# A change to a kernel

A Trainium2 kernel in raw Bass. Each change is traced through the code before it is run; then its result is given, and at the end why.

## The inputs

From the reference program:

~~~python
kernel_name = 'mk_dlrm_tower_d1_rec_r8_851d7a'
~~~

The reference program's inputs, by name, type and shape:

~~~text
dense_ctx: float32 [2048, 16]
ids: int32 [2048, 40]
tbl_0: float32 [1000, 64]
tbl_1: float32 [12500, 64]
tbl_2: float32 [1250, 64]
tbl_3: float32 [1250, 64]
tbl_4: float32 [125000, 64]
tbl_5: float32 [12500, 64]
tbl_6: float32 [12500, 64]
tbl_7: float32 [1000, 64]
tbl_8: float32 [125000, 64]
tbl_9: float32 [12500, 64]
tbl_10: float32 [1000, 64]
tbl_11: float32 [1000, 64]
tbl_12: float32 [1000, 64]
tbl_13: float32 [125000, 64]
tbl_14: float32 [1000, 64]
tbl_15: float32 [1250, 64]
tbl_16: float32 [1250, 64]
tbl_17: float32 [12500, 64]
tbl_18: float32 [1000, 64]
tbl_19: float32 [1250, 64]
tbl_20: float32 [1000, 64]
tbl_21: float32 [1000, 64]
tbl_22: float32 [1250, 64]
tbl_23: float32 [12500, 64]
tbl_24: float32 [1250, 64]
tbl_25: float32 [12500, 64]
tbl_26: float32 [12500, 64]
tbl_27: float32 [1000, 64]
tbl_28: float32 [1250, 64]
tbl_29: float32 [1000, 64]
tbl_30: float32 [1000, 64]
tbl_31: float32 [1000, 64]
tbl_32: float32 [1000, 64]
tbl_33: float32 [1000, 64]
tbl_34: float32 [1000, 64]
tbl_35: float32 [1000, 64]
tbl_36: float32 [1000, 64]
tbl_37: float32 [1000, 64]
tbl_38: float32 [1000, 64]
tbl_39: float32 [1000, 64]
W_top1: float32 [796, 512]
b_top1: float32 [512]
W_top2: float32 [512, 256]
b_top2: float32 [256]
W_top3: float32 [256, 1]
L0_rec_param: float32 [64, 780, 64]
~~~

## The kernel

This version passes the check below.

~~~python
from contextlib import ExitStack
from itertools import product
import concourse.bass as bass
import numpy as np
from concourse import mybir
F32 = mybir.dt.float32
I32 = mybir.dt.int32
ALU = mybir.AluOpType
ACT = mybir.ActivationFunctionType
AX = mybir.AxisListType
P = 128
FIELDS = 40
E = 64
B = 2048
CH = 512
NCH = B // CH
BT = CH // P
DENSE = 16
H1, H2 = 512, 256
DUOS = FIELDS // 2
ROWS = 8
ROW_DUOS = ROWS // 2
HALVES = 2
SECOND = 14
KEPT = HALVES * ROW_DUOS
BATCH = 4
SAMPLES = []
for _m in range(ROW_DUOS, DUOS):
    SAMPLES.append((_m, 0))
    if _m >= SECOND:
        SAMPLES.append((_m, 1))
FIELD_UNITS = []
for _m in range(1, DUOS):
    _from = ROW_DUOS * sum(1 for _x, _h in SAMPLES if _x == _m)
    FIELD_UNITS += [("full", _m, _k) for _k in range(_from, _m)]
    if _m % 2:
        FIELD_UNITS.append(("diag", _m - 1, _m))
NF = len(FIELD_UNITS) // BATCH
NS = len(SAMPLES)
DVE_SUMS = [1, 4, 7, 9, 12, 15, 18, 20]
ACT_SUMS = [i for i in range(NS) if i not in DVE_SUMS]
BATCHES = []
for _j in range(NF):
    BATCHES.append(("fields", _j))
    while _j and sum(1 for x, _ in BATCHES if x == "samples") * (NF - 2) < NS * _j - NS:
        BATCHES.append(("samples", sum(1 for x, _ in BATCHES if x == "samples")))
NB = len(BATCHES)
NU = BATCH * NB
AT = {x: n for n, x in enumerate(BATCHES)}
assert NU == 200 and NF * BATCH == len(FIELD_UNITS)
QUADS = BATCH // 2
SLOTS = 16
GROUP_BATCHES = SLOTS // QUADS
FGROUPS = -(-NF // GROUP_BATCHES)
SGROUPS = -(-NS * 2 * ROWS // P)
PER_GROUP = P // (2 * ROWS)
GROUPS = [("fields", 0), ("samples", 0), ("fields", 1), ("samples", 1), ("fields", 2), ("samples", 2), ("fields", 3)]
NG = len(GROUPS)
GROUP_NO = {x: n for n, x in enumerate(GROUPS)}
assert NG == FGROUPS + SGROUPS
DENSE_ROW = 2 * (NF * QUADS - (FGROUPS - 1) * SLOTS)
assert DENSE_ROW + DENSE <= 32
SUM_PLACES = 2
RING = 3
PROD = 6
DPROD = 5
APROD = 6
SLACK = 1
LAYER_BATCHES = (9, 14, 19, 24, 29, 35, 41)
RAW = 4
STAGE = 4
ZS = 9
TURN = 10
LEAD = 12
FLIGHT = 4
HASTY = 80
AHEAD = 1
FIRST = {0: 0}
LAST = {}
for _b, (_kind, _x) in enumerate(BATCHES):
    for _i in range(BATCH):
        _u = BATCH * _b + _i
        _used = FIELD_UNITS[BATCH * _x + _i][1:] if _kind == "fields" else SAMPLES[_x][:1]
        for _d in _used:
            LAST[_d] = _u
        for _d in range(max(_used) + 1):
            FIRST.setdefault(_d, _u)
SUM_AT = {}
for _c in range(NCH):
    for _b, (_kind, _x) in enumerate(BATCHES):
        if _kind == "fields" and (_c, _x) != (NCH - 1, NF - 1):
            _next = BATCHES[(_b + 1) % NB][0]
            SUM_AT[NU * _c + BATCH * _b + (6 if _next == "samples" else 5)] = (_c, _x)
def apart(at):
    return not any(at - 4 <= x <= at for x in SUM_AT)
AUX_AT = {}
DUO_AT = {}
_at = -TURN
_early = min(FIRST[_d] - TURN * _d for _d in range(DUOS)) - LEAD
for _c in range(NCH):
    for _d in range(DUOS):
        _at = max(0, min(max(_at + TURN - 1, NU * _c + TURN * _d + _early), NU * _c + FIRST[_d]))
        DUO_AT[_c, _d] = _at
        if _at < NU * _c + FIRST[_d] - 4:
            DUO_AT[_c, _d] = next((_at + u for u in (0, 1, -1, 2, -2, 3) if apart(_at + u)), _at)
        AUX_AT.setdefault(DUO_AT[_c, _d], []).append(("duo", _c, _d))
def clear(at):
    return not any(at - 5 < x < at + 4 for x in AUX_AT)
LAYERS = [("h1", 0), ("h1", 1), ("h1", 2), ("h1", 3), ("h2", 0), ("h2", 1), ("y", 0)]
for _c in range(NCH - 1):
    for _b, (_x, _n) in zip(LAYER_BATCHES, LAYERS):
        _at = NU * (_c + 1) + BATCH * _b
        AUX_AT[next((u for u in range(_at, _at + 12) if clear(u)), _at)] = [(_x, _c, _n)]
REDUCE_AT = {}
ROOM = {"h1": 5, "h2": 3}
_waiting = []
for _n in range(NCH * NU):
    _c, _u = divmod(_n, NU)
    _kind, _x = BATCHES[_u // BATCH]
    if _kind == "samples" and _x in DVE_SUMS:
        _waiting.append((_c, _x, _u % BATCH))
    _room = (_n in SUM_AT) + sum(ROOM.get(x[0], 0) for x in AUX_AT.get(_n + 1, ()))
    if _n == NCH * NU - 1 or len(_waiting) == DPROD:
        _room = max(_room, len(_waiting) if _n == NCH * NU - 1 else 1)
    for _ in range(min(_room, len(_waiting))):
        REDUCE_AT.setdefault(_n, []).append(_waiting.pop(0))
ACT_AT = {}
_at = 0
for _c in range(NCH):
    for _i in ACT_SUMS:
        for _t in range(BATCH):
            _at = max(_at + 3, 4 * (NB * _c + AT["samples", _i] + 1) + 2 * _t + SLACK)
            ACT_AT.setdefault(_at // 4, []).append((_c, _i, _t))
_last = {}
for _n, _sums in ACT_AT.items():
    for _c, _i, _t in _sums:
        _last[_c, _i // PER_GROUP] = max(_last.get((_c, _i // PER_GROUP), 0), BATCH * _n + 6)
for _n, _sums in REDUCE_AT.items():
    for _c, _i, _t in _sums:
        _last[_c, _i // PER_GROUP] = max(_last.get((_c, _i // PER_GROUP), 0), _n + 4)
for _c, _g in sorted(_last):
    if (_c, _g) != (NCH - 1, SGROUPS - 1):
        _at = _last[_c, _g]
        AUX_AT[next((u for u in range(_at, _at + 12) if clear(u)), _at)] = [("turn", _c, _g)]
AUX = [x for at in sorted(AUX_AT) for x in AUX_AT[at]]
AUX_NO = {x: n for n, x in enumerate(AUX)}
PLACE = {}
FREED = {}
_until = []
for _c in range(NCH):
    for _d in range(0, DUOS, 2):
        _free = [n for n, last in enumerate(_until) if last + RING + 1 < DUO_AT[_c, _d]]
        _n = _free[0] if _free else len(_until)
        FREED[_c, _d] = _until[_n] if _free else None
        _until[_n : _n + 1] = [NU * _c + max(LAST[_d], LAST[_d + 1])]
        PLACE[_c, _d], PLACE[_c, _d + 1] = 2 * _n, 2 * _n + 1
PLACES = 2 * len(_until)
def pair_index(r, c):
    return r * (2 * FIELDS - 1 - r) // 2 + c - r - 1
def fm_mlp_kernel(nc, dense_t, ids_t, tables, param_b, W1g, b1t, W2t, b2t, W3t, out):
    out_v = out.rearrange("(a n) o -> a (n o)", n=CH)
    with ExitStack() as ctx:
        def sb(name, shape, dt=F32):
            return ctx.enter_context(nc.sbuf_tensor(name, shape, dt))
        def sem(name):
            return ctx.enter_context(nc.semaphore(name))
        ident = sb("ident", [P, P])
        sel = sb("sel", [P, 62])
        idx = sb("idx", [P, NCH, FIELDS, BT], I32)
        kept = sb("kept", [P, 2, HALVES, BT, ROW_DUOS * P])
        stage = sb("stage", [P, STAGE, BT, P])
        emb = sb("emb", [P, PLACES, CH])
        raw = sb("raw", [P, RAW, BATCH * P])
        prod = sb("prod", [P, PROD, 2, CH])
        act_prod = sb("act_prod", [P, APROD, 2, CH])
        dve_prod = sb("dve_prod", [P, DPROD, 2, CH])
        sums = sb("sums", [P, BT, SUM_PLACES * P])
        z = sb("z", [P, ZS, CH])
        W1 = sb("W1", [P, NG, H1])
        W2 = sb("W2", [P, H1 // P, H2])
        W3 = sb("W3", [P, H2 // P])
        b1 = sb("b1", [P, H1 // P])
        b2 = sb("b2", [P, H2 // P])
        h1 = sb("h1", [P, H1 // P, CH])
        h2 = sb("h2", [P, H2 // P, CH])
        y_out = h1[0:1, 0, :]
        ring = ctx.enter_context(nc.psum_tensor("ring", [P, RING, 2, CH], F32))
        z_ps = ctx.enter_context(nc.psum_tensor("z_ps", [P, CH], F32))
        aux = ctx.enter_context(nc.psum_tensor("aux", [P, CH], F32))
        first_idx_loaded = sem("first_idx_loaded")
        idx_loaded = sem("idx_loaded")
        consts_loaded = sem("consts_loaded")
        consts_made = sem("consts_made")
        ident_zero = sem("ident_zero")
        sel_zero = sem("sel_zero")
        sums_zero = sem("sums_zero")
        pool_waited = sem("pool_waited")
        kept_gathered = [[sem(f"kept_gathered{i}_{j}") for j in range(KEPT)] for i in range(2)]
        stage_gathered = [sem(f"stage_gathered{i}") for i in range(STAGE)]
        raw_loaded = [sem(f"raw_loaded{i}") for i in range(RAW)]
        unit_ready = sem("unit_ready")
        prod_done = sem("prod_done")
        act_reduced = sem("act_reduced")
        dve_reduced = sem("dve_reduced")
        group_summed = sem("group_summed")
        z_saved = sem("z_saved")
        dense_loaded = sem("dense_loaded")
        aux_ready = sem("aux_ready")
        aux_saved = sem("aux_saved")
        tail_ready = sem("tail_ready")
        tail_saved = sem("tail_saved")
        stored = sem("stored")
        def staged(c, d):
            if d < KEPT:
                at = P * (d % ROW_DUOS)
                return kept[:, c % 2, d // ROW_DUOS, :, at : at + P], kept_gathered[c % 2][d], c // 2
            n = (DUOS - KEPT) * c + d - KEPT
            return stage[:, n % STAGE, :, :], stage_gathered[n % STAGE], n // STAGE
        def z_place(c, kind, g):
            return (NG * c + GROUP_NO[kind, g]) % ZS
        def z_tenant(c, kind, g):
            return (NG * c + GROUP_NO[kind, g] - ZS) // NG
        def sampled(c, i, t):
            by = DVE_SUMS if i in DVE_SUMS else ACT_SUMS
            return BT * (len(by) * c + by.index(i)) + t
        def group_end(c, by, g):
            return BT * (len(by) * c + sum(1 for i in by if i < PER_GROUP * (g + 1)))
        def sums_place(c, g):
            return P * ((SGROUPS * c + g) % SUM_PLACES)
        def sums_of(c, i):
            at = sums_place(c, i // PER_GROUP) + 2 * ROWS * (i % PER_GROUP)
            return slice(at, at + 2 * ROWS)
        def sums_tenant(c, i):
            return divmod(SGROUPS * c + i // PER_GROUP - SUM_PLACES, SGROUPS)
        block = ctx.enter_context(nc.Block())
        @block.sync
        def _(sp):
            def load_weights(n):
                if n >= RAW:
                    sp.wait_ge(unit_ready, BATCH * (n - RAW + 1))
                sp.dma_start(raw[:, n % RAW, :], param_b[n % NB]).then_inc(raw_loaded[n % RAW], 16)
            def load_dense(c):
                sp.wait_ge(z_saved, FGROUPS * (c + 1))
                sp.dma_start(
                    z[DENSE_ROW : DENSE_ROW + DENSE, z_place(c, "fields", FGROUPS - 1), :],
                    dense_t[:, CH * c : CH * c + CH],
                ).then_inc(dense_loaded, 16)
            sp.dma_start(idx[:, 0, :, :], ids_t[:, 0, :, :]).then_inc(first_idx_loaded, 16)
            for n in range(2):
                load_weights(n)
            sp.dma_start(idx[:, 1:, :, :], ids_t[:, 1:, :, :]).then_inc(idx_loaded, 16)
            for n in range(2, RAW):
                load_weights(n)
            sp.dma_start(b1[:], b1t).then_inc(consts_loaded, 16)
            sp.dma_start(b2[:], b2t).then_inc(consts_loaded, 16)
            sp.dma_start(W3[:], W3t).then_inc(consts_loaded, 16)
            sp.dma_start(W1[:], W1g).then_inc(consts_loaded, 16)
            sp.dma_start(W2[:], W2t).then_inc(consts_loaded, 16)
            for n in range(RAW, NCH * NB):
                load_weights(n)
                if n >= NB and n % NB == RAW + 1:
                    load_dense(n // NB - 1)
            load_dense(NCH - 1)
        @block.gpsimd
        def _(pool):
            pool.memset(ident[:], 0.0).then_inc(ident_zero, 1)
            pool.wait_ge(ident_zero, 1)
            pool.affine_select(
                out=ident[:], in_=ident[:], compare_op=ALU.not_equal, fill=1.0, base=0, pattern=[[-1, P]],
                channel_multiplier=1,
            ).then_inc(consts_made, 1)
            pool.wait_ge(first_idx_loaded, 16)
            pool.sem_inc(pool_waited, 1)
            for n in range(NCH * DUOS):
                c, d = divmod(n, DUOS)
                to, landed, times = staged(c, d)
                if n == DUOS:
                    pool.wait_ge(idx_loaded, 16)
                if d < KEPT:
                    if c >= 2:
                        pool.wait_ge(prod_done, NU * (c - 2) + BATCH * (AT["samples", NS - 1] + 1))
                else:
                    at = (DUOS - KEPT) * c + d - KEPT - STAGE
                    if at >= 0:
                        at = divmod(at, DUOS - KEPT)
                        pool.wait_ge(aux_ready, AUX_NO["duo", at[0], at[1] + KEPT] + 1)
                for i, (f, t) in enumerate(product((2 * d, 2 * d + 1), range(BT))):
                    if n and i == (AHEAD if n < HASTY else 0):
                        _, landed_last, times_last = staged((n - 1) // DUOS, (n - 1) % DUOS)
                        pool.wait_ge(landed_last, 16 * 2 * BT * (times_last + 1))
                        pool.sem_inc(pool_waited, 1)
                    if i == FLIGHT and n >= HASTY:
                        pool.wait_ge(landed, 16 * (2 * BT * times + FLIGHT))
                        pool.sem_inc(pool_waited, 1)
                    pool.indirect_dma_start(
                        to[:, t, E * (f % 2) : E * (f % 2) + E], None, tables[f],
                        bass.IndirectOffsetOnAxis(ap=idx[:, c, f, t : t + 1], axis=0),
                    ).then_inc(landed, 16)
        @block.scalar
        def _(act):
            def save_aux(kind, c, n):
                act.wait_ge(aux_ready, AUX_NO[kind, c, n] + 1)
                if kind == "duo":
                    if n % 2 == 0 and FREED[c, n] is not None:
                        act.wait_ge(prod_done, FREED[c, n] + 1)
                    act.activation(emb[:, PLACE[c, n], :], aux[:], ACT.Copy).then_inc(aux_saved, 1)
                elif kind == "turn":
                    if z_tenant(c, "samples", n) >= 0:
                        act.wait_ge(aux_ready, AUX_NO["h1", z_tenant(c, "samples", n), H1 // P - 1] + 1)
                    act.activation(z[:, z_place(c, "samples", n), :], aux[:], ACT.Copy).then_inc(aux_saved, 1)
                elif kind == "h1":
                    if (c, n) == (0, 0):
                        act.wait_ge(consts_loaded, 16 * 5)
                    elif n == 0:
                        act.wait_ge(stored, 16 * c)
                    act.activation(h1[:, n, :], aux[:], ACT.Relu, bias=b1[:, n : n + 1]).then_inc(aux_saved, 1)
                elif kind == "h2":
                    act.activation(h2[:, n, :], aux[:], ACT.Relu, bias=b2[:, n : n + 1]).then_inc(aux_saved, 1)
                else:
                    act.activation(y_out, aux[0:1, :], ACT.Copy).then_inc(aux_saved, 1)
                    act.wait_ge(aux_saved, AUX_NO[kind, c, n] + 1)
                    act.dma_start(out_v[c : c + 1, :], y_out).then_inc(stored, 16)
            def save_z(c, g):
                act.wait_ge(group_summed, FGROUPS * c + g + 1)
                if z_tenant(c, "fields", g) >= 0:
                    act.wait_ge(aux_ready, AUX_NO["h1", z_tenant(c, "fields", g), H1 // P - 1] + 1)
                act.activation(z[:, z_place(c, "fields", g), :], z_ps[:], ACT.Copy).then_inc(z_saved, 1)
            def reduce(c, i, t):
                tenant = sums_tenant(c, i)
                if tenant[0] < 0:
                    act.wait_ge(sums_zero, 1)
                else:
                    act.wait_ge(aux_ready, AUX_NO["turn", tenant[0], tenant[1]] + 1)
                act.wait_ge(prod_done, NU * c + BATCH * AT["samples", i] + t + 1)
                for j in range(2 * ROWS):
                    at = E * (j % ROWS)
                    part = act_prod[:, sampled(c, i, t) % APROD, j // ROWS, at : at + E]
                    at = sums_of(c, i).start + j
                    op = act.activation(part, part, ACT.Copy, accum_out=sums[:, t, at : at + 1])
                op.then_inc(act_reduced, 1)
            for n in range(NCH * NB):
                for x in ACT_AT.get(n, ()):
                    reduce(*x)
                for u in range(BATCH * n, BATCH * n + BATCH):
                    for kind, c, i in AUX_AT.get(u, ()):
                        save_aux(kind, c, i)
                    if u in SUM_AT:
                        c, j = SUM_AT[u]
                        if j % GROUP_BATCHES == GROUP_BATCHES - 1 or j == NF - 1:
                            save_z(c, j // GROUP_BATCHES)
            last = NCH - 1
            for n in range(NCH * NB, max(ACT_AT) + 1):
                for x in ACT_AT.get(n, ()):
                    reduce(*x)
            save_z(last, FGROUPS - 1)
            act.wait_ge(tail_ready, 1)
            act.wait_ge(stored, 16 * last)
            act.activation(z[:, z_place(last, "samples", SGROUPS - 1), :], aux[:], ACT.Copy).then_inc(tail_saved, 1)
            for m in range(H1 // P):
                act.wait_ge(tail_ready, 1 + m + 1)
                act.activation(h1[:, m, :], ring[:, m // 2, m % 2, :], ACT.Relu, bias=b1[:, m : m + 1]).then_inc(
                    tail_saved, 1
                )
            for m in range(H2 // P):
                act.wait_ge(tail_ready, 1 + H1 // P + m + 1)
                act.activation(h2[:, m, :], ring[:, 2, m, :], ACT.Relu, bias=b2[:, m : m + 1]).then_inc(tail_saved, 1)
            act.wait_ge(tail_ready, 1 + H1 // P + H2 // P + 1)
            act.activation(y_out, aux[0:1, :], ACT.Copy).then_inc(tail_saved, 1)
            act.wait_ge(tail_saved, 1 + H1 // P + H2 // P + 1)
            act.dma_start(out_v[last : last + 1, :], y_out).then_inc(stored, 16)
            act.wait_ge(stored, 16 * NCH)
        @block.vector
        def _(dve):
            def reduce(c, i, t):
                tenant = sums_tenant(c, i)
                if tenant[0] < 0:
                    dve.wait_ge(sums_zero, 1)
                else:
                    dve.wait_ge(aux_ready, AUX_NO["turn", tenant[0], tenant[1]] + 1)
                dve.wait_ge(prod_done, NU * c + BATCH * AT["samples", i] + t + 1)
                made = dve_prod[:, sampled(c, i, t) % DPROD, :, :].rearrange("p a (j e) -> p (a j) e", e=E)
                dve.tensor_reduce(sums[:, t, sums_of(c, i)], made, AX.X, ALU.add).then_inc(dve_reduced, 1)
            dve.memset(sums[:], 0.0).then_inc(sums_zero, 1)
            dve.memset(sel[:], 0.0).then_inc(sel_zero, 1)
            dve.wait_ge(sel_zero, 1)
            dve.memset(sel[0:E, 30:31], 1.0).then_inc(consts_made, 1)
            dve.memset(sel[E:P, 31:32], 1.0).then_inc(consts_made, 1)
            for n in range(NCH * NU):
                c, u = divmod(n, NU)
                kind, x = BATCHES[u // BATCH]
                t = u % BATCH
                dve.wait_ge(unit_ready, n + 1)
                if kind == "fields":
                    shape, m, k = FIELD_UNITS[BATCH * x + t]
                    if shape == "full":
                        by = emb[:, PLACE[c, k] : PLACE[c, k] + 1, :].to_broadcast([P, 2, CH])
                    else:
                        by = emb[:, PLACE[c, m] : PLACE[c, m] + 2, :]
                    to = prod[:, (BATCH * (NF * c + x) + t) % PROD, :, :]
                else:
                    by = kept[:, c % 2, SAMPLES[x][1], t : t + 1, :].to_broadcast([P, 2, CH])
                    made = sampled(c, x, t)
                    if x in ACT_SUMS:
                        if made >= APROD:
                            dve.wait_ge(act_reduced, made - APROD + 1)
                        to = act_prod[:, made % APROD, :, :]
                    else:
                        if made >= DPROD:
                            dve.wait_ge(dve_reduced, made - DPROD + 1)
                        to = dve_prod[:, made % DPROD, :, :]
                dve.tensor_tensor(to, ring[:, n % RING, :, :], by, ALU.mult).then_inc(prod_done, 1)
                for x in REDUCE_AT.get(n, ()):
                    reduce(*x)
        @block.tensor
        def _(pe):
            pe.wait_ge(consts_made, 3)
            def layer1(to, c, m, groups):
                for g in groups:
                    mm = pe.matmul(
                        to, W1[:, g, P * m : P * m + P], z[:, (NG * c + g) % ZS, :], start=(g == 0), stop=(g == NG - 1)
                    )
                return mm
            def layer2(to, m, groups):
                for g in groups:
                    mm = pe.matmul(
                        to, W2[:, g, P * m : P * m + P], h1[:, g, :], start=(g == 0), stop=(g == H1 // P - 1)
                    )
                return mm
            def layer3(to):
                for g in range(H2 // P):
                    mm = pe.matmul(to, W3[:, g : g + 1], h2[:, g, :], start=(g == 0), stop=(g == H2 // P - 1))
                return mm
            def turn_sums(c, g):
                pe.wait_ge(act_reduced, group_end(c, ACT_SUMS, g))
                pe.wait_ge(dve_reduced, group_end(c, DVE_SUMS, g))
                for t in range(BT):
                    mm = pe.transpose(aux[:, P * t : P * t + P], sums[:, t, sums_place(c, g) : sums_place(c, g) + P], ident[:])
                return mm
            def spare_bank(kind, c, n):
                no = AUX_NO[kind, c, n]
                if no:
                    pe.wait_ge(aux_saved, no)
                if kind == "duo":
                    source, landed, times = staged(c, n)
                    pe.wait_ge(landed, 16 * 2 * BT * (times + 1))
                    for t in range(BT):
                        mm = pe.transpose(aux[:, P * t : P * t + P], source[:, t, :], ident[:])
                elif kind == "turn":
                    mm = turn_sums(c, n)
                elif kind == "h1":
                    if n == 0:
                        pe.wait_ge(consts_loaded, 16 * 5)
                        pe.wait_ge(dense_loaded, 16 * (c + 1))
                    mm = layer1(aux[:], c, n, range(NG))
                elif kind == "h2":
                    mm = layer2(aux[:], n, range(H1 // P))
                else:
                    mm = layer3(aux[0:1, :])
                mm.then_inc(aux_ready, 1)
            def make_unit(n):
                c, u = divmod(n, NU)
                kind, x = BATCHES[u // BATCH]
                t = u % BATCH
                at = n // BATCH
                if t == 0:
                    pe.wait_ge(raw_loaded[at % RAW], 16 * (at // RAW + 1))
                newest = max([d for d in range(DUOS) if FIRST[d] == u], default=0)
                if newest:
                    pe.wait_ge(aux_saved, AUX_NO["duo", c, newest] + 1)
                if n >= RING:
                    pe.wait_ge(prod_done, n - RING + 1)
                if kind == "fields":
                    shape, m, k = FIELD_UNITS[BATCH * x + t]
                    odd = m if shape == "full" else k
                    w = raw[:, at % RAW, P * t : P * t + P]
                    pe.matmul(ring[:, n % RING, 0, :], w[0:E], emb[0:E, PLACE[c, m], :], start=True, stop=True)
                    pe.matmul(
                        ring[:, n % RING, 1, :], w[E:P], emb[E:P, PLACE[c, odd], :], start=True, stop=True
                    ).then_inc(unit_ready, 1)
                else:
                    columns = emb[:, PLACE[c, SAMPLES[x][0]], P * t : P * t + P]
                    pe.matmul(ring[:, n % RING, 0, :], columns[0:E], raw[0:E, at % RAW, :], start=True, stop=True)
                    pe.matmul(
                        ring[:, n % RING, 1, :], columns[E:P], raw[E:P, at % RAW, :], start=True, stop=True
                    ).then_inc(unit_ready, 1)
            def sum_batch(c, j):
                pe.wait_ge(prod_done, NU * c + BATCH * (AT["fields", j] + 1))
                g = j // GROUP_BATCHES
                if j % GROUP_BATCHES == 0 and c + g:
                    pe.wait_ge(z_saved, FGROUPS * c + g)
                for i in range(QUADS):
                    slot = (QUADS * j + i) % SLOTS
                    for q in range(4):
                        mm = pe.matmul(
                            z_ps[32 * q : 32 * q + 32, :], sel[:, 30 - 2 * slot : 62 - 2 * slot],
                            prod[:, (BATCH * (NF * c + j) + 2 * i + q // 2) % PROD, q % 2, :],
                            start=(slot == 0), stop=(slot == SLOTS - 1 or (j == NF - 1 and i == QUADS - 1)),
                        )
                if j % GROUP_BATCHES == GROUP_BATCHES - 1 or j == NF - 1:
                    mm.then_inc(group_summed, 1)
            for n in range(NCH * NU):
                for kind, c, i in AUX_AT.get(n, ()):
                    spare_bank(kind, c, i)
                make_unit(n)
                if n in SUM_AT:
                    sum_batch(*SUM_AT[n])
            last = NCH - 1
            sum_batch(last, NF - 1)
            pe.wait_ge(z_saved, FGROUPS * NCH - 1)
            for m in range(H1 // P - 1):
                layer1(ring[:, m // 2, m % 2, :], last, m, range(NG - 2))
            pe.wait_ge(aux_saved, len(AUX))
            turn_sums(last, SGROUPS - 1).then_inc(tail_ready, 1)
            m = H1 // P - 1
            layer1(ring[:, m // 2, m % 2, :], last, m, range(NG - 2))
            pe.wait_ge(tail_saved, 1)
            pe.wait_ge(dense_loaded, 16 * NCH)
            for m in range(H1 // P):
                layer1(ring[:, m // 2, m % 2, :], last, m, range(NG - 2, NG)).then_inc(tail_ready, 1)
            for m in range(H2 // P):
                if m == 0:
                    for g in range(H1 // P):
                        pe.wait_ge(tail_saved, 1 + g + 1)
                        mm = layer2(ring[:, 2, m, :], m, [g])
                else:
                    mm = layer2(ring[:, 2, m, :], m, range(H1 // P))
                mm.then_inc(tail_ready, 1)
            pe.wait_ge(tail_saved, 1 + H1 // P + H2 // P)
            layer3(aux[0:1, :]).then_inc(tail_ready, 1)
def kernel(**inputs):
    import concourse.bacc as bacc
    from concourse.bass_utils import run_bass_kernel_spmd
    nc = bacc.Bacc("TRN2", target_bir_lowering=False, num_devices=1)
    W = {k: np.asarray(v) for k, v in inputs.items()}
    param = W["L0_rec_param"]
    param_b = np.zeros((NB, 2, E, BATCH, 2, E), param.dtype)
    W1g = np.zeros((P, NG, H1), W["W_top1"].dtype)
    for b, (kind, x) in enumerate(BATCHES):
        for i, side in product(range(BATCH), range(2)):
            if kind == "samples":
                for h in range(2):
                    m, half = SAMPLES[x]
                    r, c = ROWS * half + 2 * i + h, 2 * m + side
                    param_b[b, side, :, i, h] = param[:, pair_index(r, c)]
                    g, row = divmod(2 * ROWS * x + ROWS * side + 2 * i + h, P)
                    W1g[row, GROUP_NO["samples", g]] = W["W_top1"][pair_index(r, c)]
                continue
            shape, m, k = FIELD_UNITS[BATCH * x + i]
            q, j = divmod(2 * (BATCH * x + i) + side, 4)
            g, slot = divmod(q, SLOTS)
            for h in range(2):
                row = 32 * j + 2 * slot + h
                if shape == "full":
                    r, c = 2 * k + h, 2 * m + side
                    param_b[b, side, :, i, h] = param[:, pair_index(r, c)]
                elif side == 0 and h == 1:
                    r, c = 2 * m, 2 * m + 1
                    param_b[b, side, :, i, h] = param[:, pair_index(r, c)].T
                elif side == 1 and h == 0:
                    r, c = 2 * k, 2 * k + 1
                    param_b[b, side, :, i, h] = param[:, pair_index(r, c)]
                else:
                    continue
                W1g[row, GROUP_NO["fields", g]] = W["W_top1"][pair_index(r, c)]
    W1g[DENSE_ROW : DENSE_ROW + DENSE, NG - 1] = W["W_top1"][-DENSE:]
    arrays = {
        "dense_t": np.ascontiguousarray(W["dense_ctx"].T),
        "ids_t": np.ascontiguousarray(W["ids"].reshape(NCH, BT, P, FIELDS).transpose(2, 0, 3, 1)),
        "param_b": param_b.reshape(NB, P, BATCH * P),
        "W1g": W1g,
        "b1t": np.ascontiguousarray(W["b_top1"].reshape(H1 // P, P).T),
        "W2t": np.ascontiguousarray(W["W_top2"].reshape(H1 // P, P, H2).transpose(1, 0, 2)),
        "b2t": np.ascontiguousarray(W["b_top2"].reshape(H2 // P, P).T),
        "W3t": np.ascontiguousarray(W["W_top3"].reshape(H2 // P, P).T),
    }
    for f in range(FIELDS):
        arrays[f"tbl_{f}"] = np.ascontiguousarray(W[f"tbl_{f}"])
    ap = {
        name: nc.dram_tensor(name, a.shape, mybir.dt.from_np(a.dtype), kind="ExternalInput").ap()
        for name, a in arrays.items()
    }
    out = nc.dram_tensor("out", (B, 1), F32, kind="ExternalOutput").ap()
    tables = [ap[f"tbl_{f}"] for f in range(FIELDS)]
    fm_mlp_kernel(
        nc, ap["dense_t"], ap["ids_t"], tables, ap["param_b"], ap["W1g"], ap["b1t"], ap["W2t"], ap["b2t"], ap["W3t"],
        out,
    )
    r = run_bass_kernel_spmd(nc, [arrays], core_ids=[0])
    return r.results[0]["out"]
~~~

## The check

Each version is built for the chip and then run in the instruction-level simulator with its race detector on. The run must end, and the outputs must be finite and agree with the reference within bounds. A version can fail by a data race, a semaphore race, a deadlock, NaN or inf, wrong values, a read of memory that it has not written, or a refusal by the build. The simulator fills memory that was never written with NaN and refuses most reads of bytes that still belong to an earlier tile.

## Change 1, to the kernel above

~~~diff
--- before.py
+++ after.py
@@ -18,23 +18,31 @@
 DENSE = 16
 H1, H2 = 512, 256
 DUOS = FIELDS // 2
+FIELD_AT = list(range(8)) + list(range(34, 40)) + list(range(8, 34))
+HOT = [4, 5, 6]
+VOCAB = 1000
+PIECES = 8
+PIECE = VOCAB // PIECES
+RANKED = HOT + [d for d in range(DUOS) if d not in HOT]
+RANK = {d: n for n, d in enumerate(RANKED)}
 ROWS = 8
-ROW_DUOS = ROWS // 2
-HALVES = 2
+ROW_DUOS = [[0, 1, 2, 3], [4, 5, 6, 7]]
+KEPT = ROW_DUOS[0] + ROW_DUOS[1]
+HALVES = len(ROW_DUOS)
+SIDE = ROWS // 2
 SECOND = 14
-KEPT = HALVES * ROW_DUOS
 BATCH = 4
-SAMPLES = []
-for _m in range(ROW_DUOS, DUOS):
-    SAMPLES.append((_m, 0))
-    if _m >= SECOND:
-        SAMPLES.append((_m, 1))
+def rank(duos):
+    return max(RANK[d] for d in duos)
+SAMPLES = [(_m, 0) for _m in range(SIDE, DUOS)] + [(_m, 1) for _m in range(SECOND, DUOS)]
+SAMPLES.sort(key=lambda x: (rank([x[0]] + ROW_DUOS[x[1]]), x))
 FIELD_UNITS = []
-for _m in range(1, DUOS):
-    _from = ROW_DUOS * sum(1 for _x, _h in SAMPLES if _x == _m)
-    FIELD_UNITS += [("full", _m, _k) for _k in range(_from, _m)]
+for _m in range(DUOS):
+    _done = [d for x, h in SAMPLES if x == _m for d in ROW_DUOS[h]]
+    FIELD_UNITS += [("full", _m, _k) for _k in range(_m) if _k not in _done]
     if _m % 2:
         FIELD_UNITS.append(("diag", _m - 1, _m))
+FIELD_UNITS.sort(key=lambda x: rank(x[1:]))
 NF = len(FIELD_UNITS) // BATCH
 NS = len(SAMPLES)
 DVE_SUMS = [1, 4, 7, 9, 12, 15, 18, 20]
@@ -71,19 +79,21 @@
 STAGE = 4
 ZS = 9
 TURN = 10
-LEAD = 12
-FLIGHT = 4
-HASTY = 80
-AHEAD = 1
-FIRST = {0: 0}
+LEAD = 4
+FIRST = {}
 LAST = {}
 for _b, (_kind, _x) in enumerate(BATCHES):
     for _i in range(BATCH):
         _u = BATCH * _b + _i
-        _used = FIELD_UNITS[BATCH * _x + _i][1:] if _kind == "fields" else SAMPLES[_x][:1]
-        for _d in _used:
-            LAST[_d] = _u
-        for _d in range(max(_used) + 1):
+        if _kind == "fields":
+            _used = FIELD_UNITS[BATCH * _x + _i][1:]
+            for _d in _used:
+                LAST[_d] = _u
+        else:
+            _m, _h = SAMPLES[_x]
+            _used = [_m] + ROW_DUOS[_h]
+            LAST[_m] = _u
+        for _d in RANKED[: rank(_used) + 1]:
             FIRST.setdefault(_d, _u)
 SUM_AT = {}
 for _c in range(NCH):
@@ -96,21 +106,24 @@
 AUX_AT = {}
 DUO_AT = {}
 _at = -TURN
-_early = min(FIRST[_d] - TURN * _d for _d in range(DUOS)) - LEAD
+_early = min(FIRST[_d] - TURN * RANK[_d] for _d in RANKED) - LEAD
 for _c in range(NCH):
-    for _d in range(DUOS):
-        _at = max(0, min(max(_at + TURN - 1, NU * _c + TURN * _d + _early), NU * _c + FIRST[_d]))
+    for _d in RANKED:
+        _at = max(0, min(max(_at + TURN - 1, NU * _c + TURN * RANK[_d] + _early), NU * _c + FIRST[_d]))
         DUO_AT[_c, _d] = _at
         if _at < NU * _c + FIRST[_d] - 4:
             DUO_AT[_c, _d] = next((_at + u for u in (0, 1, -1, 2, -2, 3) if apart(_at + u)), _at)
         AUX_AT.setdefault(DUO_AT[_c, _d], []).append(("duo", _c, _d))
 def clear(at):
     return not any(at - 5 < x < at + 4 for x in AUX_AT)
+def place(at, use):
+    AUX_AT.setdefault(next((u for u in range(at, at + 12) if clear(u)), at), []).append(use)
+for _n, _d in enumerate(HOT):
+    place(NU // 8 + 20 * _n, ("back", 0, _d))
 LAYERS = [("h1", 0), ("h1", 1), ("h1", 2), ("h1", 3), ("h2", 0), ("h2", 1), ("y", 0)]
 for _c in range(NCH - 1):
     for _b, (_x, _n) in zip(LAYER_BATCHES, LAYERS):
-        _at = NU * (_c + 1) + BATCH * _b
-        AUX_AT[next((u for u in range(_at, _at + 12) if clear(u)), _at)] = [(_x, _c, _n)]
+        place(NU * (_c + 1) + BATCH * _b, (_x, _c, _n))
 REDUCE_AT = {}
 ROOM = {"h1": 5, "h2": 3}
 _waiting = []
@@ -140,24 +153,25 @@
         _last[_c, _i // PER_GROUP] = max(_last.get((_c, _i // PER_GROUP), 0), _n + 4)
 for _c, _g in sorted(_last):
     if (_c, _g) != (NCH - 1, SGROUPS - 1):
-        _at = _last[_c, _g]
-        AUX_AT[next((u for u in range(_at, _at + 12) if clear(u)), _at)] = [("turn", _c, _g)]
+        place(_last[_c, _g], ("turn", _c, _g))
 AUX = [x for at in sorted(AUX_AT) for x in AUX_AT[at]]
 AUX_NO = {x: n for n, x in enumerate(AUX)}
 PLACE = {}
 FREED = {}
 _until = []
 for _c in range(NCH):
-    for _d in range(0, DUOS, 2):
+    for _d in [d for d in RANKED if d % 2 == 0]:
         _free = [n for n, last in enumerate(_until) if last + RING + 1 < DUO_AT[_c, _d]]
         _n = _free[0] if _free else len(_until)
         FREED[_c, _d] = _until[_n] if _free else None
         _until[_n : _n + 1] = [NU * _c + max(LAST[_d], LAST[_d + 1])]
         PLACE[_c, _d], PLACE[_c, _d + 1] = 2 * _n, 2 * _n + 1
 PLACES = 2 * len(_until)
+GATHERS = [(_c, _d) for _c in range(NCH) for _d in RANKED if _c or _d not in HOT]
+STAGED = [x for x in GATHERS if x[1] not in KEPT]
 def pair_index(r, c):
     return r * (2 * FIELDS - 1 - r) // 2 + c - r - 1
-def fm_mlp_kernel(nc, dense_t, ids_t, tables, param_b, W1g, b1t, W2t, b2t, W3t, out):
+def fm_mlp_kernel(nc, dense_t, ids_t, hot_ids, tables, param_b, W1g, b1t, W2t, b2t, W3t, out):
     out_v = out.rearrange("(a n) o -> a (n o)", n=CH)
     with ExitStack() as ctx:
         def sb(name, shape, dt=F32):
@@ -167,7 +181,7 @@
         ident = sb("ident", [P, P])
         sel = sb("sel", [P, 62])
         idx = sb("idx", [P, NCH, FIELDS, BT], I32)
-        kept = sb("kept", [P, 2, HALVES, BT, ROW_DUOS * P])
+        kept = sb("kept", [P, 2, HALVES, BT, SIDE * P])
         stage = sb("stage", [P, STAGE, BT, P])
         emb = sb("emb", [P, PLACES, CH])
         raw = sb("raw", [P, RAW, BATCH * P])
@@ -184,18 +198,23 @@
         h1 = sb("h1", [P, H1 // P, CH])
         h2 = sb("h2", [P, H2 // P, CH])
         y_out = h1[0:1, 0, :]
+        codes = sb("codes", [P, PIECES])
         ring = ctx.enter_context(nc.psum_tensor("ring", [P, RING, 2, CH], F32))
         z_ps = ctx.enter_context(nc.psum_tensor("z_ps", [P, CH], F32))
         aux = ctx.enter_context(nc.psum_tensor("aux", [P, CH], F32))
         first_idx_loaded = sem("first_idx_loaded")
         idx_loaded = sem("idx_loaded")
+        hot_loaded = [sem(f"hot_loaded{i}") for i in range(len(HOT))]
+        codes_made = sem("codes_made")
+        hot_made = sem("hot_made")
+        hot_used = sem("hot_used")
         consts_loaded = sem("consts_loaded")
         consts_made = sem("consts_made")
         ident_zero = sem("ident_zero")
         sel_zero = sem("sel_zero")
         sums_zero = sem("sums_zero")
         pool_waited = sem("pool_waited")
-        kept_gathered = [[sem(f"kept_gathered{i}_{j}") for j in range(KEPT)] for i in range(2)]
+        kept_gathered = [[sem(f"kept_gathered{i}_{j}") for j in range(len(KEPT))] for i in range(2)]
         stage_gathered = [sem(f"stage_gathered{i}") for i in range(STAGE)]
         raw_loaded = [sem(f"raw_loaded{i}") for i in range(RAW)]
         unit_ready = sem("unit_ready")
@@ -211,11 +230,21 @@
         tail_saved = sem("tail_saved")
         stored = sem("stored")
         def staged(c, d):
-            if d < KEPT:
-                at = P * (d % ROW_DUOS)
-                return kept[:, c % 2, d // ROW_DUOS, :, at : at + P], kept_gathered[c % 2][d], c // 2
-            n = (DUOS - KEPT) * c + d - KEPT
+            if d in KEPT:
+                half, at = divmod(KEPT.index(d), SIDE)
+                return kept[:, c % 2, half, :, P * at : P * at + P], kept_gathered[c % 2][KEPT.index(d)], (
+                    c // 2 - (d in HOT and c % 2 == 0)
+                )
+            n = STAGED.index((c, d))
             return stage[:, n % STAGE, :, :], stage_gathered[n % STAGE], n // STAGE
+        def hot_table(j, side):
+            at = j * 2 * 2 * CH + side * PIECES * E
+            return act_prod.rearrange("p a b n -> p (a b n)")[0:PIECE, at : at + PIECES * E]
+        def hot_id(j, side):
+            at = (j * 2 + 1) * 2 * CH + side * CH
+            return act_prod.bitcast(I32).rearrange("p a b n -> p (a b n)")[0:PIECE, at : at + CH]
+        def one_hot(side, k):
+            return (kept[0:PIECE, 1, k // BT, k % BT, :], z[0:PIECE, k, :])[side]
         def z_place(c, kind, g):
             return (NG * c + GROUP_NO[kind, g]) % ZS
         def z_tenant(c, kind, g):
@@ -246,17 +275,23 @@
                     dense_t[:, CH * c : CH * c + CH],
                 ).then_inc(dense_loaded, 16)
             sp.dma_start(idx[:, 0, :, :], ids_t[:, 0, :, :]).then_inc(first_idx_loaded, 16)
-            for n in range(2):
+            for j, d in enumerate(HOT):
+                for side in range(2):
+                    sp.dma_start(hot_id(j, side), hot_ids[:, 2 * j + side, :]).then_inc(hot_loaded[j], 16)
+                    sp.dma_start(
+                        hot_table(j, side), tables[2 * d + side].rearrange("(p k) e -> p (k e)", k=PIECES)
+                    ).then_inc(hot_loaded[j], 16)
+            for n in range(RAW):
                 load_weights(n)
             sp.dma_start(idx[:, 1:, :, :], ids_t[:, 1:, :, :]).then_inc(idx_loaded, 16)
-            for n in range(2, RAW):
+            for n in range(RAW, 3 * RAW):
                 load_weights(n)
             sp.dma_start(b1[:], b1t).then_inc(consts_loaded, 16)
             sp.dma_start(b2[:], b2t).then_inc(consts_loaded, 16)
             sp.dma_start(W3[:], W3t).then_inc(consts_loaded, 16)
             sp.dma_start(W1[:], W1g).then_inc(consts_loaded, 16)
             sp.dma_start(W2[:], W2t).then_inc(consts_loaded, 16)
-            for n in range(RAW, NCH * NB):
+            for n in range(3 * RAW, NCH * NB):
                 load_weights(n)
                 if n >= NB and n % NB == RAW + 1:
                     load_dense(n // NB - 1)
@@ -269,28 +304,26 @@
                 out=ident[:], in_=ident[:], compare_op=ALU.not_equal, fill=1.0, base=0, pattern=[[-1, P]],
                 channel_multiplier=1,
             ).then_inc(consts_made, 1)
+            pool.iota(
+                codes[:], pattern=[[1, PIECES]], base=0, channel_multiplier=PIECES, allow_small_or_imprecise_dtypes=True
+            ).then_inc(codes_made, 1)
             pool.wait_ge(first_idx_loaded, 16)
             pool.sem_inc(pool_waited, 1)
-            for n in range(NCH * DUOS):
-                c, d = divmod(n, DUOS)
+            for n, (c, d) in enumerate(GATHERS):
                 to, landed, times = staged(c, d)
-                if n == DUOS:
+                if n == DUOS - len(HOT):
                     pool.wait_ge(idx_loaded, 16)
-                if d < KEPT:
+                    pool.wait_ge(aux_ready, AUX_NO["duo", 0, HOT[-1]] + 1)
+                if d in KEPT:
                     if c >= 2:
                         pool.wait_ge(prod_done, NU * (c - 2) + BATCH * (AT["samples", NS - 1] + 1))
-                else:
-                    at = (DUOS - KEPT) * c + d - KEPT - STAGE
-                    if at >= 0:
-                        at = divmod(at, DUOS - KEPT)
-                        pool.wait_ge(aux_ready, AUX_NO["duo", at[0], at[1] + KEPT] + 1)
+                elif STAGED.index((c, d)) >= STAGE:
+                    tenant = STAGED[STAGED.index((c, d)) - STAGE]
+                    pool.wait_ge(aux_ready, AUX_NO["duo", tenant[0], tenant[1]] + 1)
                 for i, (f, t) in enumerate(product((2 * d, 2 * d + 1), range(BT))):
-                    if n and i == (AHEAD if n < HASTY else 0):
-                        _, landed_last, times_last = staged((n - 1) // DUOS, (n - 1) % DUOS)
+                    if n and i == 1:
+                        _, landed_last, times_last = staged(*GATHERS[n - 1])
                         pool.wait_ge(landed_last, 16 * 2 * BT * (times_last + 1))
-                        pool.sem_inc(pool_waited, 1)
-                    if i == FLIGHT and n >= HASTY:
-                        pool.wait_ge(landed, 16 * (2 * BT * times + FLIGHT))
                         pool.sem_inc(pool_waited, 1)
                     pool.indirect_dma_start(
                         to[:, t, E * (f % 2) : E * (f % 2) + E], None, tables[f],
@@ -304,6 +337,8 @@
                     if n % 2 == 0 and FREED[c, n] is not None:
                         act.wait_ge(prod_done, FREED[c, n] + 1)
                     act.activation(emb[:, PLACE[c, n], :], aux[:], ACT.Copy).then_inc(aux_saved, 1)
+                elif kind == "back":
+                    act.activation(staged(c, n)[0], aux.rearrange("p (t n) -> p t n", n=P), ACT.Copy).then_inc(aux_saved, 1)
                 elif kind == "turn":
                     if z_tenant(c, "samples", n) >= 0:
                         act.wait_ge(aux_ready, AUX_NO["h1", z_tenant(c, "samples", n), H1 // P - 1] + 1)
@@ -385,6 +420,15 @@
             dve.wait_ge(sel_zero, 1)
             dve.memset(sel[0:E, 30:31], 1.0).then_inc(consts_made, 1)
             dve.memset(sel[E:P, 31:32], 1.0).then_inc(consts_made, 1)
+            dve.wait_ge(codes_made, 1)
+            for j in range(len(HOT)):
+                dve.wait_ge(hot_loaded[j], 16 * 4)
+                for k, side in product(range(PIECES), range(2)):
+                    if j:
+                        dve.wait_ge(hot_used, 2 * (PIECES * (j - 1) + k + 1))
+                    dve.tensor_scalar(
+                        one_hot(side, k), hot_id(j, side), codes[0:PIECE, k : k + 1], None, ALU.is_equal
+                    ).then_inc(hot_made, 1)
             for n in range(NCH * NU):
                 c, u = divmod(n, NU)
                 kind, x = BATCHES[u // BATCH]
@@ -399,6 +443,8 @@
                     to = prod[:, (BATCH * (NF * c + x) + t) % PROD, :, :]
                 else:
                     by = kept[:, c % 2, SAMPLES[x][1], t : t + 1, :].to_broadcast([P, 2, CH])
+                    if c == 0 and SAMPLES[x][1] == 1:
+                        dve.wait_ge(aux_saved, AUX_NO["back", 0, HOT[-1]] + 1)
                     made = sampled(c, x, t)
                     if x in ACT_SUMS:
                         if made >= APROD:
@@ -440,11 +486,25 @@
                 no = AUX_NO[kind, c, n]
                 if no:
                     pe.wait_ge(aux_saved, no)
-                if kind == "duo":
+                if kind == "duo" and c == 0 and n in HOT:
+                    j = HOT.index(n)
+                    pe.wait_ge(hot_loaded[j], 16 * 4)
+                    for k, side in product(range(PIECES), range(2)):
+                        pe.wait_ge(hot_made, 2 * (PIECES * j + k) + side + 1)
+                        mm = pe.matmul(
+                            aux[E * side : E * side + E, :], hot_table(j, side)[:, E * k : E * k + E],
+                            one_hot(side, k), start=(k == 0), stop=(k == PIECES - 1),
+                        ).then_inc(hot_used, 1)
+                elif kind == "duo":
                     source, landed, times = staged(c, n)
                     pe.wait_ge(landed, 16 * 2 * BT * (times + 1))
                     for t in range(BT):
                         mm = pe.transpose(aux[:, P * t : P * t + P], source[:, t, :], ident[:])
+                elif kind == "back":
+                    for t in range(BT):
+                        mm = pe.transpose(
+                            aux[:, P * t : P * t + P], emb[:, PLACE[c, n], P * t : P * t + P], ident[:]
+                        )
                 elif kind == "turn":
                     mm = turn_sums(c, n)
                 elif kind == "h1":
@@ -464,9 +524,9 @@
                 at = n // BATCH
                 if t == 0:
                     pe.wait_ge(raw_loaded[at % RAW], 16 * (at // RAW + 1))
-                newest = max([d for d in range(DUOS) if FIRST[d] == u], default=0)
-                if newest:
-                    pe.wait_ge(aux_saved, AUX_NO["duo", c, newest] + 1)
+                newest = max([RANK[d] for d in RANKED if FIRST[d] == u], default=-1)
+                if newest >= 0:
+                    pe.wait_ge(aux_saved, AUX_NO["duo", c, RANKED[newest]] + 1)
                 if n >= RING:
                     pe.wait_ge(prod_done, n - RING + 1)
                 if kind == "fields":
@@ -535,15 +595,21 @@
     param = W["L0_rec_param"]
     param_b = np.zeros((NB, 2, E, BATCH, 2, E), param.dtype)
     W1g = np.zeros((P, NG, H1), W["W_top1"].dtype)
+    def pair(r, c):
+        a, b = FIELD_AT[r], FIELD_AT[c]
+        return pair_index(min(a, b), max(a, b))
+    def of_pair(r, c):
+        w = param[:, pair(r, c)]
+        return w if FIELD_AT[r] < FIELD_AT[c] else w.T
     for b, (kind, x) in enumerate(BATCHES):
         for i, side in product(range(BATCH), range(2)):
             if kind == "samples":
                 for h in range(2):
                     m, half = SAMPLES[x]
-                    r, c = ROWS * half + 2 * i + h, 2 * m + side
-                    param_b[b, side, :, i, h] = param[:, pair_index(r, c)]
+                    r, c = 2 * ROW_DUOS[half][i] + h, 2 * m + side
+                    param_b[b, side, :, i, h] = of_pair(r, c)
                     g, row = divmod(2 * ROWS * x + ROWS * side + 2 * i + h, P)
-                    W1g[row, GROUP_NO["samples", g]] = W["W_top1"][pair_index(r, c)]
+                    W1g[row, GROUP_NO["samples", g]] = W["W_top1"][pair(r, c)]
                 continue
             shape, m, k = FIELD_UNITS[BATCH * x + i]
             q, j = divmod(2 * (BATCH * x + i) + side, 4)
@@ -552,20 +618,23 @@
                 row = 32 * j + 2 * slot + h
                 if shape == "full":
                     r, c = 2 * k + h, 2 * m + side
-                    param_b[b, side, :, i, h] = param[:, pair_index(r, c)]
+                    param_b[b, side, :, i, h] = of_pair(r, c)
                 elif side == 0 and h == 1:
                     r, c = 2 * m, 2 * m + 1
-                    param_b[b, side, :, i, h] = param[:, pair_index(r, c)].T
+                    param_b[b, side, :, i, h] = of_pair(r, c).T
                 elif side == 1 and h == 0:
                     r, c = 2 * k, 2 * k + 1
-                    param_b[b, side, :, i, h] = param[:, pair_index(r, c)]
+                    param_b[b, side, :, i, h] = of_pair(r, c)
                 else:
                     continue
-                W1g[row, GROUP_NO["fields", g]] = W["W_top1"][pair_index(r, c)]
+                W1g[row, GROUP_NO["fields", g]] = W["W_top1"][pair(r, c)]
     W1g[DENSE_ROW : DENSE_ROW + DENSE, NG - 1] = W["W_top1"][-DENSE:]
+    ids = W["ids"][:, FIELD_AT]
+    hot_fields = [2 * d + side for d in HOT for side in range(2)]
     arrays = {
         "dense_t": np.ascontiguousarray(W["dense_ctx"].T),
-        "ids_t": np.ascontiguousarray(W["ids"].reshape(NCH, BT, P, FIELDS).transpose(2, 0, 3, 1)),
+        "ids_t": np.ascontiguousarray(ids.reshape(NCH, BT, P, FIELDS).transpose(2, 0, 3, 1)),
+        "hot_ids": np.ascontiguousarray(np.broadcast_to(ids[:CH, hot_fields].T, (PIECE, len(hot_fields), CH))),
         "param_b": param_b.reshape(NB, P, BATCH * P),
         "W1g": W1g,
         "b1t": np.ascontiguousarray(W["b_top1"].reshape(H1 // P, P).T),
@@ -580,10 +649,10 @@
         for name, a in arrays.items()
     }
     out = nc.dram_tensor("out", (B, 1), F32, kind="ExternalOutput").ap()
-    tables = [ap[f"tbl_{f}"] for f in range(FIELDS)]
+    tables = [ap[f"tbl_{f}"] for f in FIELD_AT]
     fm_mlp_kernel(
-        nc, ap["dense_t"], ap["ids_t"], tables, ap["param_b"], ap["W1g"], ap["b1t"], ap["W2t"], ap["b2t"], ap["W3t"],
-        out,
+        nc, ap["dense_t"], ap["ids_t"], ap["hot_ids"], tables, ap["param_b"], ap["W1g"], ap["b1t"], ap["W2t"],
+        ap["b2t"], ap["W3t"], out,
     )
     r = run_bass_kernel_spmd(nc, [arrays], core_ids=[0])
     return r.results[0]["out"]
~~~

### Trace

1. The diff, hunk by hunk.
 - Constants: `FIELD_AT`, `HOT=[4,5,6]`, `RANK`; `ROW_DUOS` and `KEPT` become lists; `SAMPLES` and `FIELD_UNITS` are sorted by rank.
 - `FIRST`/`LAST`, `DUO_AT` and `PLACE` follow `RANKED`. `place()` appends to `AUX_AT`. Three "back" uses of `aux` appear.
 - `codes`, `hot_loaded`, `codes_made`, `hot_made` and `hot_used` are new. Views of `act_prod` hold tables and ids; `kept[.,1]` and `z` hold one-hots.
 - SP: hot loads, and weights 4..11 before the constants. Pool: `iota`, `GATHERS`, `STAGED`. ACT: "back" copy. DVE: compares and one wait. PE: one-hot matmuls, "back" transposes, rank wait.
 - Host: permuted fields, `of_pair`, `hot_ids`.

2. Counts. Full units are 190 - 4*16 - 4*6 = 102; with 10 diagonals that is 112 = 28*4. NS is 22, so NB = 50 and NU = 200. The batch pattern depends only on these, so `SUM_AT` and `ACT_AT` keep their positions and the three asserts hold.

3. Host weights. A field unit computes the sum of e_c[k] e_r[e] w[k,e], with c on the first index of `param`. When `FIELD_AT[r] > FIELD_AT[c]` the roles swap, and `w.T` supplies exactly that. The side 0 diagonal puts field 2m on index k, so it needs `of_pair(r, c).T`. Samples take r from `ROW_DUOS[half][i]`, which matches the column order of `kept`. W1 rows use the same `pair`. Values agree.

4. Hot views. `hot_table` starts at 2048j + 512*side and `hot_id` at 2048j + 1024 + 512*side; j=2 ends at 6144 = 6*2*512, exactly `act_prod`. Partition p holds rows 8p+k, and `codes[p,k]` = 8p+k. Ids are in batch order 128t+p, as are `emb` columns. HOT maps to fields 34..39; their tables of 1000 rows are printed, the range of their ids is not. Integers this small are exact in the fp32 compare.

5. Do the interleaved matmul groups clear each other? Side 0 writes `aux[0:64]`, side 1 `aux[64:128]`. The Trainium skill's PSUM page says `first_mm` clears the bank only on the quadrants written: 0,1 against 2,3. K = 125 starts at partition 0 for both operands. Neither sum is lost.

6. Handshake. DVE compare (j,k,side) brings `hot_made` to 2(8j+k)+side+1, PE's value. For j=1, k=0 DVE waits `hot_used` 2, both reads of k=0; at j=2, k=7 it waits 32. Each `hot_loaded[j]` receives four DMAs and both waiters ask for 64.

7. Can the start lock? Units 0..3 have ranks 1,1,2,2, so `DUO_AT` is 0, 0, 2 for duos 4, 5, 6. PE makes units 0 and 1 between hot duos 5 and 6; units 0..2 need no `prod_done`. DVE can finish all 48 compares without a unit, and ACT saves `aux` in the same order. The start drains.

8. Borrowed memory. The first sample product is at unit 12, and its `unit_ready` follows every hot matmul; the Trainium skill's TensorE page says matmuls complete in program order. So writes to `act_prod` are safe. `z` is first written after `group_summed` or a turn's `aux_ready`, later on PE. `kept[.,1]` is first gathered at n=17, after `aux_ready` for duo 6. All three are ordered.

9. Back copies. The target is `kept[:,0,1,:,128*at...]`, skipped by chunk 0 gathers. Their positions are about 25, 46 and 65..76. The first half 1 sample is sample 11, batch 27, unit 108. DVE waits for the third back there; PE has already passed it, so the unit ring of three cannot lock. Duos 4..7 are last used at units 84..87, so `emb` is intact. Chunk 2 gathers wait for the last sample's `prod_done`, which follows DVE's wait on `aux_saved`.

10. Semaphore generations. For HOT in chunk 2 `times` is 1-1 = 0, target 128; in chunk 1 it is 0 and in chunk 3 it is 1. Others in chunk 2 have 1, target 256. Pool waits for the previous duo's full count at i == 1, which `HASTY=80` already did for all n < 80. The stage tenant is four entries back in `STAGED`, read by PE before its `aux_ready`.

11. Does every use follow its load? FIRST by rank is 0,0,2,4,4,6,8,16,24,32,42,56,68,84,96,112,128,144,158,180. `DUO_AT` is at most that, with 131 for the last. Sample 0 at unit 12 needs rank 6, done at 8. A sample's gathered kept rows are ordered through PE's landed wait and `unit_ready`.

12. Space. `_early` = 32-90-4 = -62, so chunk 1's `_at` starts at 138, shifted to 139. Slots: pairs 4, 6, 0, 2 take 0..3; 8 and 10 reuse 2 and 3; 12 and 14 take 4 and 5; 16 and 18 reuse 0 and 1. Chunk 1 pairs 4, 6 and 0 take 6, 7 and 8; pair 2 at 191 reuses the one ending at 181. PLACES = 18, `emb` = 36864 bytes.
 The others: ident 512, sel 248, idx 2560, kept 32768, stage 8192, raw 8192, prod 24576, act_prod 24576, dve_prod 20480, sums 4096, z 18432, W1 14336, W2 4096, small 32, h1 8192, h2 4096, codes 32, together 175416. The total is 212280 against about 212,800. It fits by about 550 bytes; padding of the small tensors to 32 bytes adds 72.

13. SP order. Weights up to n=11 wait `unit_ready` 32 before the constants are issued. Units before 32 need neither constants nor the later idx load. `load_dense` starts at n=54, still inside the loop. No cycle.

14. Operands. `tensor_scalar` reads SBUF int32 and a [125,1] fp32 pointer in the same start quadrant. The back copy reads PSUM on ACT, which is legal. The last hot matmul carries `hot_used` and then `aux_ready`; whether an instruction may hold two increments is not shown, and no printed rule forbids it.

15. Weighing. No fault follows from the printed lines. The residual risks are the double increment, the tight space and the unseen range of the ids. The riskiest new access is DVE's product into `act_prod` over hot tables, closed by `dve.wait_ge(unit_ready, n + 1)`. The forecast is a pass.

Verdict before the run: it passes the check (chance of passing: 80 in 100).

### Result

The version was refused by the build.

~~~text
AssertionError: I-9396: 2 semaphore updates (hot_used, aux_ready) on one instruction; bass accepts 1. The compiler would reject aux_ready. Put aux_ready on a later instruction.
  line 653, in kernel: fm_mlp_kernel(
  line 460, in fm_mlp_kernel: @block.tensor
  line 563, in _: spare_bank(kind, c, i)
  line 519, in spare_bank: mm.then_inc(aux_ready, 1)
~~~

## Trying a fix

Step 14 raised this as an open risk: bass accepts one semaphore update per instruction. In the hot branch of `spare_bank`, each of the 16 matmuls receives `.then_inc(hot_used, 1)`. The last, with `k` 7 and `side` 1, stays in `mm`, and `mm.then_inc(aux_ready, 1)` adds the second update. The added `hot_used` line set this off. The repair must keep `aux_ready` a proof of that matmul's completion and still hold DVE from overwriting each one-hot until it is read. Counting `hot_used` only after side 1 of `k` 0 to 6 gives 7 per duo; for `k` 7, DVE can wait for the previous duo's `aux_ready`. A trailing sequencer increment such as `sem_inc` would not prove completion without a wait or an explicit drain. Other branches put one update on their last instruction.

~~~diff
--- before.py
+++ after.py
@@ -425,6 +425,8 @@
                 dve.wait_ge(hot_loaded[j], 16 * 4)
                 for k, side in product(range(PIECES), range(2)):
-                    if j:
-                        dve.wait_ge(hot_used, 2 * (PIECES * (j - 1) + k + 1))
+                    if j and k < PIECES - 1:
+                        dve.wait_ge(hot_used, (PIECES - 1) * (j - 1) + k + 1)
+                    elif j:
+                        dve.wait_ge(aux_ready, AUX_NO["duo", 0, HOT[j - 1]] + 1)
                     dve.tensor_scalar(
                         one_hot(side, k), hot_id(j, side), codes[0:PIECE, k : k + 1], None, ALU.is_equal
@@ -495,5 +497,7 @@
                             aux[E * side : E * side + E, :], hot_table(j, side)[:, E * k : E * k + E],
                             one_hot(side, k), start=(k == 0), stop=(k == PIECES - 1),
-                        ).then_inc(hot_used, 1)
+                        )
+                        if side and k < PIECES - 1:
+                            mm.then_inc(hot_used, 1)
                 elif kind == "duo":
                     source, landed, times = staged(c, n)
~~~

Every hot matmul now carries at most one update. For `j` 1, DVE waits for `hot_used` 1 to 7, then `aux_ready` 1; for `j` 2, for 8 to 14, then `aux_ready` 2. Matmuls complete in order, so each side 1 count also covers side 0. The waits point to the same or earlier matmuls than before, so no cycle is added. A race or a value fault hidden behind the refused build remains the main risk; a pass is likely. Chance of passing: 84 in 100.

The patched version passed the check.

The pass confirms this pair of edits in the simulator; neither edit was tried alone and the patched version was not run on a chip. The patch cures the fault. Each DVE wait still names the same matmul as before, so the forecast's "same or earlier" is true but loose. No overlap is given up. Incrementing `hot_used` on every hot matmul except the last of a duo, 15 per duo, should also do if the `hot_used` waits are recounted and `k` 7 still waits for `aux_ready`.

## Why change 1 failed

The deciding rule is the builder's own, stated by its message: one semaphore update per instruction. Before the change, every branch of `spare_bank` left `mm` without an update, and the single `mm.then_inc(aux_ready, 1)` after the branches gave it its only update. The build stopped while emitting the first hot duo, at the first entry of `AUX_AT[0]`.

On a chip. The build refuses this version, so no program exists and nothing reaches a chip.

The trace in hindsight. Step 14 saw the pair of updates, then let it go because "no printed rule forbids it". Silence was taken as permission, and step 15 kept the point only as a residual risk beneath a forecast of a pass. The printed code gave a hint, though not the rule: in the passing kernel each instruction receives at most one `then_inc`. The new branch was the only one to hand the tail an `mm` already carrying an update.

Step 6 recounted the handshake correctly, with waits up to 32, but those numbers rest on the sixteenth matmul updating `hot_used`, the update that collides. The doubt of steps 4 and 15 about the ids concerns lines that the patched version keeps, and it passed. The space sum of 212280 bytes adds up from the terms printed. Step 13 has a slip: `n >= NB and n % NB == RAW + 1` with `NB` = 50 and `RAW` = 4 first holds at n = 55, not 54, which is still inside the loop and changes nothing.

To carry over. When a branch adds its own `then_inc` to an instruction that a shared tail also increments, count the semaphore updates on that last instruction: this builder accepts one on a compute instruction such as this matmul. If one signal moves to the other semaphore, recount the waits on both.
